# A change to a kernel

A Trainium2 kernel in raw Bass. Each change is traced through the code before it is run; then its result is given, and at the end why.

## The reference

~~~python
import numpy as np
import jax
import jax.numpy as jnp
def _softmax(x, axis=-1):
    return jax.nn.softmax(x, axis=axis)
def _gelu(x):
    return jax.nn.gelu(x, approximate=True)
def _silu(x):
    return jax.nn.silu(x)
def _sigmoid(x):
    return jax.nn.sigmoid(x)
def _layernorm(x, axis=-1, eps=1e-05):
    m = jnp.mean(x, axis=axis, keepdims=True)
    v = jnp.var(x, axis=axis, keepdims=True)
    return (x - m) / jnp.sqrt(v + eps)
def _scatter_add(tgt, idx, src, axis=0):
    return tgt.at[idx].add(src)
def _segment_sum(src, seg, n):
    return jax.ops.segment_sum(src, seg, n)
kernel_name = 'mk_adj_resnorm_d1_adj_r2_a5696c'
def setup_inputs(seed: int=0):
    np.random.seed(seed)
    _w = jnp.asarray
    def _rec_inputs():
        import jax
        import jax.numpy as jnp
        _gk = jax.random.key(seed)
        x = -0.0005207 + 1.001 * jax.random.normal(jax.random.fold_in(_gk, 1), (4096, 128), jnp.float32)
        _a = jax.random.bernoulli(jax.random.fold_in(_gk, 2), 0.000488281, (4096, 4096))
        _a = jnp.logical_or(_a, jnp.swapaxes(_a, -1, -2))
        _a = jnp.logical_or(_a, jnp.eye(4096, dtype=bool))
        _af = _a.astype(jnp.float32)
        _af = _af * jax.random.uniform(jax.random.fold_in(_gk, 3), (4096, 4096), jnp.float32, 0.05, 5.41998)
        adj = _af
        return (x, adj)
    x, adj = _rec_inputs()
    def _L0_gnn_setup():
        import jax, jax.numpy as jnp
        import numpy as np
        N = 4096
        C = 128
        key = jax.random.key(seed)
        k1, k2, k3 = jax.random.split(key, 3)
        x = jax.random.normal(k1, (N, C), dtype=jnp.float32)
        evals = jax.random.uniform(k2, (N,), dtype=jnp.float32)
        evecs = jax.random.normal(k3, (N, N), dtype=jnp.float32)
        t = jnp.ones((1,), dtype=jnp.float32)
        return {'x': x, 'evals': evals, 'evecs': evecs, 't': t}
    _L0_gnn_all = _L0_gnn_setup()
    _L0_gnn_in = {k: v for k, v in _L0_gnn_all.items() if k in ('evals', 't')}
    del _L0_gnn_all
    return {'x': x, 'adj': adj, 'L0_gnn_evals': _L0_gnn_in['evals'], 'L0_gnn_t': _L0_gnn_in['t']}
def reference(x, adj, L0_gnn_evals, L0_gnn_t):
    import jax
    import jax.numpy as jnp
    def _L0_gnn_ref(x, evals, evecs, t):
        import jax, jax.numpy as jnp
        import numpy as np
        N = 4096
        C = 128
        t_eff = jnp.clip(t[0], 1e-08, None)
        x_spec = jnp.einsum('nk,nc->kc', evecs, x)
        coefs = jnp.exp(-evals * t_eff)[:, None]
        out = jnp.einsum('nk,kc->nc', evecs, coefs * x_spec)
        return out
    x = _layernorm(x + _L0_gnn_ref(x, L0_gnn_evals, adj, L0_gnn_t), axis=-1)
    return x
_drawn_inputs = setup_inputs
def setup_inputs(seed=0):
    import zlib
    import numpy as np
    out = dict(_drawn_inputs(seed))
    spreads = {}
    factors = {}
    for name, (base, spread) in spreads.items():
        noise = np.random.default_rng([zlib.crc32(name.encode()), seed]).standard_normal(out[name].shape)
        drawn = base * np.exp(spread * noise) if base else spread * noise
        out[name] = jnp.asarray(drawn.astype(out[name].dtype))
    for name, factor in factors.items():
        out[name] = (out[name] * factor).astype(out[name].dtype)
    return out
~~~

## The kernel

This version passes the check below.

~~~python
from contextlib import ExitStack
import concourse.bass as bass
from concourse import mybir
F32 = mybir.dt.float32
F32R = mybir.dt.float32r
ALU = mybir.AluOpType
ACT = mybir.ActivationFunctionType
P = 128
Q = 32
W = 512
U = W // P
BUFFERS = 4
KEPT = 8
PASSING = 2
TURN = 16
EPS = 1e-5
T_MIN = 1e-8
def heat_layernorm(nc: bass.Bass, x: bass.AP, adj: bass.AP, evals: bass.AP, t: bass.AP, out: bass.AP):
    N, C = x.shape
    G = N // W
    B = N // W
    GROUPS = B * G
    TILES = GROUPS * U
    LAG = G + 1
    KT = N // P
    TURNS = (GROUPS - LAG) // TURN
    TT = TURN * U
    LEAD = LAG * U
    TAIL = TILES - LEAD
    assert C == P and N % W == 0 and TURN == 2 * G == 2 * KEPT and B % 2 == 0 and LAG % 2 == 1
    def rows(a, g):
        if g % 2 == 0:
            return a.rearrange("(g p u) c -> g p u c", p=P, u=U)[g]
        return a.rearrange("(g u p) c -> g p u c", p=P, u=U)[g]
    adj_by_quadrant = adj.rearrange("(g m r) k -> g r m k", r=Q, m=W // Q)
    with ExitStack() as ctx:
        def sb(name, shape, dt=F32):
            return ctx.enter_context(nc.sbuf_tensor(name, shape, dt))
        def sem(name):
            return ctx.enter_context(nc.semaphore(name))
        kept = sb("kept", [P, KEPT, U, W])
        passing = sb("passing", [P, PASSING, U, W])
        again = sb("again", [P, PASSING, W // Q, P])
        x_hi = sb("x_hi", [P, G, U, C], F32R)
        x_lo = sb("x_lo", [P, G, U, C], F32R)
        acc = sb("acc", [P, G, W])
        a_hi = sb("a_hi", [P, BUFFERS, W], F32R)
        a_lo = sb("a_lo", [P, BUFFERS, W], F32R)
        at_hi = sb("at_hi", [P, BUFFERS, W], F32R)
        at_lo = sb("at_lo", [P, BUFFERS, W], F32R)
        y_sb = sb("y_sb", [P, 2, W])
        s_hi = sb("s_hi", [P, 2, 2, U, C], F32R)
        s_lo = sb("s_lo", [P, 2, 2, U, C], F32R)
        ident = sb("ident", [P, P])
        evals_sb = sb("evals_sb", [KT, 2, P])
        t_sb = sb("t_sb", [KT, 1])
        neg_t = sb("neg_t", [KT, 1])
        coef_rows = sb("coef_rows", [KT, 2, P])
        coef = sb("coef", [P, 2, KT])
        eps_sb = sb("eps_sb", [P, 1])
        stats = sb("stats", [P, U, 6])
        mean_var = sb("mean_var", [P, 2, U, 2])
        std = sb("std", [P, 2, U])
        rstd = sb("rstd", [P, 2, U])
        shift = sb("shift", [P, 2, U])
        y_ps = ctx.enter_context(nc.psum_tensor("y_ps", [P, 2, W], F32))
        o_ps = ctx.enter_context(nc.psum_tensor("o_ps", [P, 2, W], F32))
        at_ps = ctx.enter_context(nc.psum_tensor("at_ps", [P, U, W], F32))
        x_loaded = [sem(f"x_loaded{g}") for g in range(G)]
        kept_loaded = [sem(f"kept_loaded{k}") for k in range(KEPT)]
        passing_loaded = [sem(f"passing_loaded{k}") for k in range(PASSING)]
        again_loaded = [sem(f"again_loaded{k}") for k in range(PASSING)]
        spectrum_loaded = sem("spectrum_loaded")
        out_stored = sem("out_stored")
        ident_zeroed = sem("ident_zeroed")
        ident_ready = sem("ident_ready")
        t_ready = sem("t_ready")
        eps_ready = sem("eps_ready")
        coef_rows_ready = sem("coef_rows_ready")
        coef_transposed = sem("coef_transposed")
        coef_ready = sem("coef_ready")
        x_hi_ready = sem("x_hi_ready")
        x_lo_ready = sem("x_lo_ready")
        x_transposed = sem("x_transposed")
        a_hi_ready = sem("a_hi_ready")
        a_lo_ready_dve = sem("a_lo_ready_dve")
        a_lo_ready_pool = sem("a_lo_ready_pool")
        first_done = sem("first_done")
        at_transposed = sem("at_transposed")
        at_turned = sem("at_turned")
        at_hi_ready = sem("at_hi_ready")
        at_lo_ready_dve = sem("at_lo_ready_dve")
        at_lo_ready_pool = sem("at_lo_ready_pool")
        second_done = sem("second_done")
        acc_written = sem("acc_written")
        y_copied = sem("y_copied")
        y_transposed = sem("y_transposed")
        s_scaled = sem("s_scaled")
        s_hi_ready = sem("s_hi_ready")
        s_ready = sem("s_ready")
        rows_transposed = sem("rows_transposed")
        stats_ready = sem("stats_ready")
        mean_var_ready = sem("mean_var_ready")
        std_ready = sem("std_ready")
        rstd_ready = sem("rstd_ready")
        shift_ready = sem("shift_ready")
        rows_ready = sem("rows_ready")
        def adj_tile(n):
            i = n // U
            return kept[:, i // 2 % KEPT, n % U] if i % 2 == 0 else passing[:, i // 2 % PASSING, n % U]
        def hi_order(j):
            if j * U <= TAIL:
                return [[j * U + u] for u in range(U)]
            return [[j * U + u, (j + 1) * U + u] if j % 2 == 0 else [] for u in range(U)]
        def hi_count(m):
            if m < TAIL + U:
                return m + 1
            return m // (2 * U) * (2 * U) + 2 * (m % U) + 1 + odd(m)
        def own(m):
            return m // U // 2 * U + m % U + 1
        def odd(m):
            return m // U % 2 == 1
        def on_pool(m):
            return m >= TAIL and odd(m)
        def pool_count(m):
            return sum(on_pool(k) for k in range(TAIL, m + 1))
        def turned_tile(m):
            return passing[:, (m // U // 2 + 1) % PASSING, m % U]
        def at_tile(m):
            return turned_tile(m) if on_pool(m) else at_ps[:, m % U]
        def at_hi_tile(m):
            return (a_hi if m >= TAIL and (m - TAIL) // BUFFERS % 2 == 0 else at_hi)[:, m % BUFFERS]
        def at_lo_tile(m):
            return (a_lo if m >= TAIL and (m - TAIL) // BUFFERS % 2 == 0 else at_lo)[:, m % BUFFERS]
        def finished(i):
            return i - LAG - 1 - (GROUPS - G)
        def s_made(i):
            return [(i // G - 1, i % G)] if i % G < 2 and G <= i <= GROUPS + 1 else []
        out_rows = [kept[:, 0:2].rearrange("p k u w -> p (k u) w")[:, g] for g in range(G)]
        block = ctx.enter_context(nc.Block())
        @block.sync
        def _(sp):
            def load_kept(i, turn=0):
                sp.dma_start(kept[:, i // 2 % KEPT], rows(adj, i % G)[:, :, bass.ts(turn * 2 + i // G, W)]
                             ).then_inc(kept_loaded[i // 2 % KEPT], 16)
            def load_passing(i, turn=0):
                sp.dma_start(passing[:, i // 2 % PASSING], rows(adj, i % G)[:, :, bass.ts(turn * 2 + i // G, W)]
                             ).then_inc(passing_loaded[i // 2 % PASSING], 16)
            def load_again(j, turn=0):
                for b in range(U):
                    columns = bass.ds(turn * (2 * W) + (j // G * W + b * P), P)
                    sp.dma_start(again[b * Q:(b + 1) * Q, j // 2 % PASSING], adj_by_quadrant[j % G, :, :, columns]
                                 ).then_inc(again_loaded[j // 2 % PASSING], 16)
            def step(i, turn=0):
                j = i - LAG
                if i % 2 == 1:
                    if 0 <= j and i + 7 < GROUPS:
                        sp.wait_ge(at_transposed, turn * (TT // 2) + own(j * U + U - 1))
                        load_kept(i + 7, turn)
                    if i + 4 < GROUPS:
                        sp.wait_ge(first_done, turn * TT + (i + 1) * U)
                        load_passing(i + 4, turn)
                elif 0 <= j and j + 4 < GROUPS:
                    sp.wait_ge(at_turned, turn * (TT // 2) + own(j * U + U - 1))
                    load_again(j + 4, turn)
            for i in range(LAG + 6):
                if i < G:
                    sp.dma_start(acc[:, i].rearrange("p (u c) -> p u c", u=U), rows(x, i)).then_inc(x_loaded[i], 16)
                if i % 2 == 0:
                    load_kept(i)
                elif i < 4:
                    load_passing(i)
                elif i <= LAG + 2:
                    step(i - 4)
                if i == LAG + 1:
                    load_again(1)
                if i == LAG + 3:
                    load_again(3)
            with sp.Fori(0, TURNS) as turn:
                for i in range(LAG, LAG + TURN):
                    step(i, turn)
            for i in range(LAG + TURNS * TURN, GROUPS + LAG):
                step(i)
            for g in range(G):
                sp.wait_ge(rows_ready, U * (g + 1))
                sp.dma_start(rows(out, g), out_rows[g].rearrange("p (u c) -> p u c", u=U)).then_inc(out_stored, 16)
            sp.wait_ge(out_stored, 16 * G)
        @block.gpsimd
        def _(pool):
            pool.memset(ident[:], 0.0).then_inc(ident_zeroed, 1)
            pool.wait_ge(ident_zeroed, 1)
            pool.affine_select(out=ident[:], in_=ident[:], compare_op=ALU.not_equal, fill=1.0, base=0,
                               pattern=[[-1, P]], channel_multiplier=1).then_inc(ident_ready, 1)
            pool.dma_start(evals_sb[:, 0], evals.rearrange("(k p) -> k p", p=P)).then_inc(spectrum_loaded, 16)
            for b in range(B):
                pool.dma_start(evals_sb[b * U:(b + 1) * U, 1].rearrange("k (b c) -> k b c", c=Q),
                              evals[b * W:(b + 1) * W].rearrange("(b k c) -> k b c", k=U, c=Q)
                              ).then_inc(spectrum_loaded, 16)
            pool.dma_start(t_sb[:], t.rearrange("(a b) -> a b", a=1).to_broadcast([KT, 1])).then_inc(spectrum_loaded, 16)
            def split_low(n, turn=0):
                pool.wait_ge(a_hi_ready, turn * TT + (n + 1))
                pool.tensor_tensor(a_lo[:, n % BUFFERS], adj_tile(n), a_hi[:, n % BUFFERS].bitcast(F32),
                                   ALU.subtract).then_inc(a_lo_ready_pool, 1)
            with pool.Fori(0, TURNS) as turn:
                for n in range(LEAD, LEAD + TT):
                    split_low(n, turn)
            for n in range(LEAD + TURNS * TT, TILES):
                split_low(n)
            for m in range(TAIL, TILES):
                if on_pool(m):
                    pool.wait_ge(at_hi_ready, hi_count(m))
                    pool.tensor_tensor(at_lo_tile(m), turned_tile(m), at_hi_tile(m).bitcast(F32),
                                       ALU.subtract).then_inc(at_lo_ready_pool, 1)
        @block.scalar
        def _(act):
            def split_x_high(g):
                act.wait_ge(x_loaded[g], 16)
                act.activation(x_hi[:, g], acc[:, g].rearrange("p (u c) -> p u c", u=U), ACT.Copy).then_inc(x_hi_ready, 1)
            def split_high(n, turn=0):
                i = n // U
                if n % U == 0 and i % 2 == 0:
                    act.wait_ge(kept_loaded[i // 2 % KEPT], turn * 16 + 16 * (i // 2 // KEPT + 1))
                if n % U == 0 and i % 2 == 1:
                    act.wait_ge(passing_loaded[i // 2 % PASSING],
                                turn * (16 * TURN // 2 // PASSING) + 16 * (i // 2 // PASSING + 1))
                if n >= BUFFERS:
                    act.wait_ge(first_done, turn * TT + (n + 1 - BUFFERS))
                act.activation(a_hi[:, n % BUFFERS], adj_tile(n), ACT.Copy).then_inc(a_hi_ready, 1)
            def split_high_transposed(m, turn=0):
                if odd(m):
                    act.wait_ge(at_turned, turn * (TT // 2) + own(m))
                    act.wait_ge(second_done, turn * TT + (m + 1 - (2 * BUFFERS if m >= TAIL else BUFFERS)))
                else:
                    act.wait_ge(at_transposed, turn * (TT // 2) + own(m))
                if TAIL <= m < TAIL + BUFFERS:
                    act.wait_ge(first_done, m + 1 - TAIL + TILES - BUFFERS)
                act.activation(at_hi_tile(m), at_tile(m), ACT.Copy).then_inc(at_hi_ready, 1)
            def copy_y(b, turn=0):
                act.wait_ge(first_done, turn * TT + G * U * (b + 1))
                if b >= 1:
                    act.wait_ge(s_ready, turn * 4 + 2 * b)
                act.activation(y_sb[:, 0], y_ps[:, b % 2], ACT.Copy).then_inc(y_copied, 1)
                act.activation(y_sb[:, 1].rearrange("p (k b c) -> p k b c", k=U, c=Q),
                               y_ps[:, b % 2].rearrange("p (b k c) -> p k b c", k=U, c=Q), ACT.Copy).then_inc(y_copied, 1)
            def split_s_high(b, order, turn=0):
                act.wait_ge(s_scaled, turn * 4 + (2 * b + order + 1))
                if b >= 2:
                    act.wait_ge(second_done, turn * TT + G * U * (b - 1))
                act.activation(s_hi[:, b % 2, order], y_sb[:, order].rearrange("p (u c) -> p u c", u=U), ACT.Copy).then_inc(s_hi_ready, 1)
            def deviation(g):
                act.wait_ge(mean_var_ready, g + 1)
                if g >= 2:
                    act.wait_ge(rstd_ready, g - 1)
                act.activation(std[:, g % 2], mean_var[:, g % 2, :, 1], ACT.Sqrt, bias=eps_sb[:]).then_inc(std_ready, 1)
            def normalise(g, u):
                act.wait_ge(shift_ready, g + 1)
                act.activation(out_rows[g][:, u * C:(u + 1) * C], y_ps[:, g % 2, u * C:(u + 1) * C], ACT.Identity,
                               scale=rstd[:, g % 2, u:u + 1], bias=shift[:, g % 2, u:u + 1]).then_inc(rows_ready, 1)
            def step(i, turn=0):
                j = i - LAG
                for u in range(U):
                    if i < GROUPS:
                        split_high(i * U + u, turn)
                    if u == 2 and i + 1 < G:
                        split_x_high(i + 1)
                    for b, order in s_made(i):
                        if order == 0 and u == 2:
                            copy_y(b, turn)
                    if j >= 0:
                        for m in hi_order(j)[u]:
                            split_high_transposed(m, turn)
                    for b, order in s_made(i - 1):
                        if u == 1:
                            split_s_high(b, order, turn)
                    if u == 1 and finished(i) >= 1:
                        deviation(finished(i) - 1)
                    if u == 3 and finished(i) >= 1:
                        normalise(finished(i) - 1, 0)
                    if u < 3 and finished(i) >= 2:
                        normalise(finished(i) - 2, u + 1)
            split_x_high(0)
            for g in range(G):
                step(g)
                act.wait_ge(x_transposed, g + 1)
                act.wait_ge(x_lo_ready, g + 1)
                act.activation(acc[:, g], at_ps[:, g % U], ACT.Copy).then_inc(acc_written, 1)
                if g == G - 2:
                    act.wait_ge(spectrum_loaded, 16 * (B + 2))
                    act.wait_ge(t_ready, 1)
                    act.activation(coef_rows[:], evals_sb[:], ACT.Exp, scale=neg_t[:]).then_inc(coef_rows_ready, 1)
            step(G)
            with act.Fori(0, TURNS) as turn:
                for i in range(LAG, LAG + TURN):
                    step(i, turn)
            act.wait_ge(eps_ready, 1)
            for i in range(LAG + TURNS * TURN, GROUPS + LAG):
                step(i)
            for u in range(1, U):
                normalise(G - 3, u)
            for g in (G - 2, G - 1):
                deviation(g)
                for u in range(U):
                    normalise(g, u)
        @block.vector
        def _(dve):
            dve.memset(eps_sb[:], EPS).then_inc(eps_ready, 1)
            def split_low(n):
                dve.wait_ge(a_hi_ready, n + 1)
                dve.tensor_tensor(a_lo[:, n % BUFFERS], adj_tile(n), a_hi[:, n % BUFFERS].bitcast(F32),
                                  ALU.subtract).then_inc(a_lo_ready_dve, 1)
            def split_x_low(g):
                dve.wait_ge(x_hi_ready, g + 1)
                dve.tensor_tensor(x_lo[:, g], acc[:, g].rearrange("p (u c) -> p u c", u=U),
                                  x_hi[:, g].bitcast(F32), ALU.subtract).then_inc(x_lo_ready, 1)
            def turn_tile(m, turn=0):
                j = m // U
                if m % U == 0:
                    dve.wait_ge(again_loaded[j // 2 % PASSING],
                                turn * (16 * U * TURN // 2 // PASSING) + 16 * U * (j // 2 // PASSING + 1))
                if not on_pool(m):
                    dve.wait_ge(at_lo_ready_dve, turn * TT + (m - U + 1))
                elif m < TAIL + 4 * U:
                    dve.wait_ge(first_done, TILES - (2 * U if m < TAIL + 2 * U else 0))
                else:
                    dve.wait_ge(at_lo_ready_pool, pool_count(m - 4 * U))
                k = m % U
                dve.transpose(at_tile(m).rearrange("p (m r) -> p m r", r=Q),
                              again[:, j // 2 % PASSING, :, k * Q:(k + 1) * Q]).then_inc(at_turned, 1)
            def split_low_transposed(m, turn=0):
                dve.wait_ge(at_hi_ready, turn * TT + hi_count(m))
                dve.tensor_tensor(at_lo_tile(m), at_tile(m),
                                  at_hi_tile(m).bitcast(F32), ALU.subtract).then_inc(at_lo_ready_dve, 1)
            def accumulate(j, turn=0):
                dve.wait_ge(second_done, turn * TT + U * (j + 1))
                dve.tensor_tensor(acc[:, j % G], o_ps[:, j % 2], acc[:, j % G], ALU.add).then_inc(acc_written, 1)
            def scale_s(b, order, turn=0):
                dve.wait_ge(y_transposed, turn * 4 + (2 * b + order + 1))
                c = coef[:, order, bass.ds(turn * (2 * U) + b * U, U)].unsqueeze(2).to_broadcast([P, U, C])
                dve.tensor_tensor(y_sb[:, order].rearrange("p (u c) -> p u c", u=U),
                                  y_ps[:, b % 2].rearrange("p (u c) -> p u c", u=U), c, ALU.mult).then_inc(s_scaled, 1)
            def split_s_low(b, order, turn=0):
                dve.wait_ge(s_hi_ready, turn * 4 + (2 * b + order + 1))
                dve.tensor_tensor(s_lo[:, b % 2, order], y_sb[:, order].rearrange("p (u c) -> p u c", u=U),
                                  s_hi[:, b % 2, order].bitcast(F32), ALU.subtract).then_inc(s_ready, 1)
            def statistics(g):
                dve.wait_ge(rows_transposed, g + 1)
                for u in range(U):
                    dve.bn_stats(stats[:, u], y_ps[:, g % 2, u * C:(u + 1) * C]).then_inc(stats_ready, 1)
                dve.wait_ge(stats_ready, U * (g + 1))
                if g >= 2:
                    dve.wait_ge(std_ready, g - 1)
                for u in range(U):
                    last = dve.bn_aggr(mean_var[:, g % 2, u], stats[:, u])
                last.then_inc(mean_var_ready, 1)
            def shift_and_scale(g):
                dve.wait_ge(std_ready, g + 1)
                if g >= 2:
                    dve.wait_ge(rows_ready, U * (g - 1))
                dve.reciprocal(rstd[:, g % 2], std[:, g % 2]).then_inc(rstd_ready, 1)
                dve.wait_ge(rstd_ready, g + 1)
                dve.scalar_tensor_tensor(shift[:, g % 2], mean_var[:, g % 2, :, 0], -1.0, rstd[:, g % 2],
                                         ALU.mult, ALU.mult).then_inc(shift_ready, 1)
            def tile_step(i, u, turn=0):
                j = i - LAG
                m = j * U + u
                for b, order in s_made(i):
                    if u == 3:
                        scale_s(b, order, turn)
                for b, order in s_made(i - 1):
                    if u == 0:
                        split_s_low(b, order, turn)
                if u == 0 and finished(i) >= 1:
                    shift_and_scale(finished(i) - 1)
                if u == 3 and finished(i) >= 0:
                    statistics(finished(i))
                ahead = 4 if m + 4 < TAIL + U else 8
                if j >= 0 and m + ahead < TILES and odd(m + ahead):
                    turn_tile(m + ahead, turn)
                if j >= 0 and m + 2 < TILES and not on_pool(m + 2):
                    split_low_transposed(m + 2, turn)
            def step(i, turn=0):
                for u in range(1, U):
                    tile_step(i, u, turn)
                tile_step(i + 1, 0, turn)
                if i >= LAG:
                    accumulate(i - LAG, turn)
            split_x_low(0)
            for n in range(LEAD):
                split_low(n)
                if n % U == 2 and n // U + 1 < G:
                    split_x_low(n // U + 1)
                if n == (G - 2) * U:
                    dve.wait_ge(spectrum_loaded, 16 * (B + 2))
                    dve.tensor_scalar(neg_t[:], t_sb[:], T_MIN, -1.0, ALU.max, ALU.mult).then_inc(t_ready, 1)
                if n == (G - 1) * U:
                    dve.wait_ge(coef_transposed, 1)
                    dve.tensor_copy(coef[:].rearrange("p o k -> p (o k)"), o_ps[:, 0, 0:2 * KT]).then_inc(coef_ready, 1)
            dve.wait_ge(coef_ready, 1)
            for u in range(U):
                tile_step(G, u)
            split_low_transposed(0)
            split_low_transposed(1)
            tile_step(LAG, 0)
            with dve.Fori(0, TURNS) as turn:
                for i in range(LAG, LAG + TURN):
                    step(i, turn)
            for i in range(LAG + TURNS * TURN, GROUPS + LAG):
                step(i)
            statistics(G - 1)
            shift_and_scale(G - 1)
        @block.tensor
        def _(pe):
            pe.wait_ge(ident_ready, 1)
            def transpose_tiles(m):
                for u in range(U):
                    last = pe.transpose(at_ps[:, m % U, u * P:(u + 1) * P],
                                        kept[:, m // U // 2 % KEPT, u, m % U * P:(m % U + 1) * P], ident[:])
                last.then_inc(at_transposed, 1)
            def first_product(n, turn=0):
                i, y = n // U, y_ps[:, n // U // G % 2]
                g, u = i % G, n % U
                first, end = g == 0 and u == 0, g == G - 1 and u == U - 1
                hi, lo = a_hi[:, n % BUFFERS], a_lo[:, n % BUFFERS]
                pe.wait_ge(a_hi_ready, turn * TT + (n + 1))
                if first and i // G >= 2:
                    pe.wait_ge(s_scaled, turn * 4 + 2 * (i // G - 1))
                pe.matmul(y, x_hi[:, g, u], hi, start=first, stop=False)
                pe.matmul(y, x_lo[:, g, u], hi, start=False, stop=False)
                if n < LEAD:
                    pe.wait_ge(a_lo_ready_dve, n + 1)
                else:
                    pe.wait_ge(a_lo_ready_pool, turn * TT + (n + 1 - LEAD))
                pe.matmul(y, x_hi[:, g, u], lo, start=False, stop=end).then_inc(first_done, 1)
            def second_product(m, turn=0):
                j, k, o = m // U, m % U, o_ps[:, m // U % 2]
                s_h, s_l = s_hi[:, j // G % 2, j % 2, k], s_lo[:, j // G % 2, j % 2, k]
                hi, lo = at_hi_tile(m), at_lo_tile(m)
                if k == 0:
                    if j % G < 2:
                        pe.wait_ge(s_ready, turn * 4 + (2 * (j // G) + j % G + 1))
                    pe.wait_ge(acc_written, turn * TURN + (G + j - 1))
                pe.wait_ge(at_hi_ready, turn * TT + hi_count(m))
                pe.matmul(o, s_h, hi, start=k == 0, stop=False)
                pe.matmul(o, s_l, hi, start=False, stop=False)
                if on_pool(m):
                    pe.wait_ge(at_lo_ready_pool, pool_count(m))
                elif m >= TAIL:
                    pe.wait_ge(at_lo_ready_dve, m + 1 - pool_count(m))
                else:
                    pe.wait_ge(at_lo_ready_dve, turn * TT + (m + 1))
                pe.matmul(o, s_h, lo, start=False, stop=k == U - 1).then_inc(second_done, 1)
            def transpose_y(b, order, turn=0):
                pe.wait_ge(y_copied, turn * 4 + 2 * (b + 1))
                if order == 1:
                    pe.wait_ge(s_scaled, turn * 4 + (2 * b + 1))
                for k in range(U):
                    last = pe.transpose(y_ps[:, b % 2, k * C:(k + 1) * C], y_sb[:, order, k * P:(k + 1) * P], ident[:])
                last.then_inc(y_transposed, 1)
            def transpose_rows(g):
                pe.wait_ge(acc_written, GROUPS + g + 1)
                if g >= 2:
                    pe.wait_ge(rows_ready, U * (g - 1))
                for u in range(U):
                    last = pe.transpose(y_ps[:, g % 2, u * C:(u + 1) * C], acc[:, g, u * P:(u + 1) * P], ident[:])
                last.then_inc(rows_transposed, 1)
            def transpose_x(g):
                pe.wait_ge(x_loaded[g], 16)
                if g >= U:
                    pe.wait_ge(acc_written, g - U + 1)
                for u in range(U):
                    last = pe.transpose(at_ps[:, g % U, u * P:(u + 1) * P], acc[:, g, u * C:(u + 1) * C], ident[:])
                last.then_inc(x_transposed, 1)
            def step(i, turn=0):
                j = i - LAG
                for u in range(U):
                    m = j * U + u
                    if j >= 0 and m + 3 < TILES and not odd(m + 3):
                        transpose_tiles(m + 3)
                    if i < GROUPS:
                        first_product(i * U + u, turn)
                    if u == 2 and i + 1 < G:
                        transpose_x(i + 1)
                    for b, order in s_made(i):
                        if u == 1:
                            transpose_y(b, order, turn)
                    if j >= 0:
                        second_product(m, turn)
                    if u == 1 and finished(i) >= 0:
                        transpose_rows(finished(i))
            transpose_x(0)
            for g in range(G):
                pe.wait_ge(x_lo_ready, g + 1)
                step(g)
                if g == G - 2:
                    pe.wait_ge(coef_rows_ready, 1)
                    for order in range(2):
                        last = pe.transpose(o_ps[:, 0, order * KT:(order + 1) * KT], coef_rows[:, order],
                                            ident[0:KT, 0:KT])
                    last.then_inc(coef_transposed, 1)
            step(G)
            pe.wait_ge(acc_written, G)
            for m in range(3):
                transpose_tiles(m)
            with pe.Fori(0, TURNS) as turn:
                for i in range(LAG, LAG + TURN):
                    step(i, turn)
            for i in range(LAG + TURNS * TURN, GROUPS + LAG):
                step(i)
            transpose_rows(G - 1)
def kernel(x, adj, L0_gnn_evals, L0_gnn_t):
    import numpy as np
    from concourse import bacc
    from concourse.bass_utils import run_bass_kernel_spmd
    nc = bacc.Bacc("TRN2", target_bir_lowering=False, num_devices=1)
    given = {"x": x, "adj": adj, "evals": L0_gnn_evals, "t": L0_gnn_t}
    arrays = {name: np.ascontiguousarray(a) for name, a in given.items()}
    ins = [nc.dram_tensor(name, a.shape, mybir.dt.from_np(a.dtype), kind="ExternalInput").ap()
           for name, a in arrays.items()]
    out = nc.dram_tensor("out", arrays["x"].shape, F32, kind="ExternalOutput").ap()
    heat_layernorm(nc, *ins, out)
    return run_bass_kernel_spmd(nc, [arrays], core_ids=[0]).results[0]["out"]
~~~

## The check

Each version is built for the chip and then run in the instruction-level simulator with its race detector on. The run must end, and the outputs must be finite and agree with the reference within bounds. A version can fail by a data race, a semaphore race, a deadlock, NaN or inf, wrong values, a read of memory that it has not written, or a refusal by the build. The simulator fills memory that was never written with NaN and refuses most reads of bytes that still belong to an earlier tile. The race detector takes semaphore waits and drains, with what follows from them, as order. Queue order serves between TensorE's matmuls and transposes, except in the row-tile case below; on another engine it does not order a compute instruction's write after an earlier compute instruction's read, whatever the distance. It also counts as data races, when nothing orders them, two engines on one PSUM bank and 32-partition quadrant, reads included; two matmuls from different row tiles of one tiling mode into one bank and quadrant; and two Pool instructions in which different Q7 cores both read or both write the same 16 partitions, the cores being counted from each operand's start partition. A wait on an engine's compute instruction covers its earlier compute instructions. Most reads of SBUF or PSUM bytes last written under another tensor's name are refused, padding included.

## Change 1, to the kernel above

~~~diff
--- before.py
+++ after.py
@@ -105,6 +105,7 @@
         rstd_ready = sem("rstd_ready")
         shift_ready = sem("shift_ready")
         rows_ready = sem("rows_ready")
+        rows_ready_dve = sem("rows_ready_dve")
         def adj_tile(n):
             i = n // U
             return kept[:, i // 2 % KEPT, n % U] if i % 2 == 0 else passing[:, i // 2 % PASSING, n % U]
@@ -136,6 +137,9 @@
             return i - LAG - 1 - (GROUPS - G)
         def s_made(i):
             return [(i // G - 1, i % G)] if i % G < 2 and G <= i <= GROUPS + 1 else []
+        def rows_ps(g, u):
+            bank = at_ps[:, 0] if g == G - 1 and u >= U // 2 else y_ps[:, g % 2]
+            return bank[:, u * C:(u + 1) * C]
         out_rows = [kept[:, 0:2].rearrange("p k u w -> p (k u) w")[:, g] for g in range(G)]
         block = ctx.enter_context(nc.Block())
         @block.sync
@@ -181,10 +185,15 @@
                     step(i, turn)
             for i in range(LAG + TURNS * TURN, GROUPS + LAG):
                 step(i)
-            for g in range(G):
+            for g in range(G - 1):
                 sp.wait_ge(rows_ready, U * (g + 1))
                 sp.dma_start(rows(out, g), out_rows[g].rearrange("p (u c) -> p u c", u=U)).then_inc(out_stored, 16)
-            sp.wait_ge(out_stored, 16 * G)
+            last_rows = out_rows[G - 1].rearrange("p (u c) -> p u c", u=U)
+            sp.wait_ge(rows_ready, U * G - U // 2)
+            sp.dma_start(rows(out, G - 1)[:, :U // 2], last_rows[:, :U // 2]).then_inc(out_stored, 16)
+            sp.wait_ge(rows_ready_dve, U // 2)
+            sp.dma_start(rows(out, G - 1)[:, U // 2:], last_rows[:, U // 2:]).then_inc(out_stored, 16)
+            sp.wait_ge(out_stored, 16 * (G + 1))
         @block.gpsimd
         def _(pool):
             pool.memset(ident[:], 0.0).then_inc(ident_zeroed, 1)
@@ -254,7 +263,7 @@
                 act.activation(std[:, g % 2], mean_var[:, g % 2, :, 1], ACT.Sqrt, bias=eps_sb[:]).then_inc(std_ready, 1)
             def normalise(g, u):
                 act.wait_ge(shift_ready, g + 1)
-                act.activation(out_rows[g][:, u * C:(u + 1) * C], y_ps[:, g % 2, u * C:(u + 1) * C], ACT.Identity,
+                act.activation(out_rows[g][:, u * C:(u + 1) * C], rows_ps(g, u), ACT.Identity,
                                scale=rstd[:, g % 2, u:u + 1], bias=shift[:, g % 2, u:u + 1]).then_inc(rows_ready, 1)
             def step(i, turn=0):
                 j = i - LAG
@@ -299,7 +308,7 @@
                 normalise(G - 3, u)
             for g in (G - 2, G - 1):
                 deviation(g)
-                for u in range(U):
+                for u in range(U if g < G - 1 else U // 2):
                     normalise(g, u)
         @block.vector
         def _(dve):
@@ -332,6 +341,11 @@
                                   at_hi_tile(m).bitcast(F32), ALU.subtract).then_inc(at_lo_ready_dve, 1)
             def accumulate(j, turn=0):
                 dve.wait_ge(second_done, turn * TT + U * (j + 1))
+                if j == GROUPS - 1:
+                    for half in (slice(0, W // 2), slice(W // 2, W)):
+                        dve.tensor_tensor(acc[:, j % G, half], o_ps[:, j % 2, half], acc[:, j % G, half],
+                                          ALU.add).then_inc(acc_written, 1)
+                    return
                 dve.tensor_tensor(acc[:, j % G], o_ps[:, j % 2], acc[:, j % G], ALU.add).then_inc(acc_written, 1)
             def scale_s(b, order, turn=0):
                 dve.wait_ge(y_transposed, turn * 4 + (2 * b + order + 1))
@@ -345,7 +359,9 @@
             def statistics(g):
                 dve.wait_ge(rows_transposed, g + 1)
                 for u in range(U):
-                    dve.bn_stats(stats[:, u], y_ps[:, g % 2, u * C:(u + 1) * C]).then_inc(stats_ready, 1)
+                    if g == G - 1 and u == U // 2:
+                        dve.wait_ge(rows_transposed, G + 1)
+                    dve.bn_stats(stats[:, u], rows_ps(g, u)).then_inc(stats_ready, 1)
                 dve.wait_ge(stats_ready, U * (g + 1))
                 if g >= 2:
                     dve.wait_ge(std_ready, g - 1)
@@ -381,7 +397,8 @@
             def step(i, turn=0):
                 for u in range(1, U):
                     tile_step(i, u, turn)
-                tile_step(i + 1, 0, turn)
+                if i < GROUPS + LAG - 1:
+                    tile_step(i + 1, 0, turn)
                 if i >= LAG:
                     accumulate(i - LAG, turn)
             split_x_low(0)
@@ -406,8 +423,14 @@
                     step(i, turn)
             for i in range(LAG + TURNS * TURN, GROUPS + LAG):
                 step(i)
+            tile_step(GROUPS + LAG, 0)
             statistics(G - 1)
             shift_and_scale(G - 1)
+            dve.wait_ge(shift_ready, G)
+            for u in range(U // 2, U):
+                dve.tensor_scalar(out_rows[G - 1][:, u * C:(u + 1) * C], rows_ps(G - 1, u),
+                                  rstd[:, (G - 1) % 2, u:u + 1], shift[:, (G - 1) % 2, u:u + 1],
+                                  ALU.mult, ALU.add).then_inc(rows_ready_dve, 1)
         @block.tensor
         def _(pe):
             pe.wait_ge(ident_ready, 1)
@@ -461,7 +484,10 @@
                 if g >= 2:
                     pe.wait_ge(rows_ready, U * (g - 1))
                 for u in range(U):
-                    last = pe.transpose(y_ps[:, g % 2, u * C:(u + 1) * C], acc[:, g, u * P:(u + 1) * P], ident[:])
+                    if g == G - 1 and u == U // 2:
+                        last.then_inc(rows_transposed, 1)
+                        pe.wait_ge(acc_written, GROUPS + G + 1)
+                    last = pe.transpose(rows_ps(g, u), acc[:, g, u * P:(u + 1) * P], ident[:])
                 last.then_inc(rows_transposed, 1)
             def transpose_x(g):
                 pe.wait_ge(x_loaded[g], 16)
~~~

### Trace

1. The diff, hunk by hunk. Constants: N=4096, G=B=8, GROUPS=64, U=4, TILES=256, LAG=9, TURNS=3, LEAD=36, TAIL=220.
- New semaphore `rows_ready_dve`.
- `rows_ps(g, u)`: for g=7, u=2,3 it gives `at_ps[:, 0]` columns 256..511; otherwise `y_ps[:, g % 2]`.
- Sync: the store of group 7 is split into two DMAs; the final wait is 16·9.
- Scalar `normalise` reads `rows_ps`; group 7 gets only u=0,1.
- Vector `accumulate(63)` is split into two halves, with two increments of `acc_written`.
- `statistics(7)` gets a wait `rows_transposed >= 9` before u=2.
- `tile_step(73, 0)` moves after `accumulate(63)`.
- Vector normalises u=2,3 of group 7 with `tensor_scalar`.
- Tensor `transpose_rows(7)` is split, with an extra increment and an extra wait.

2. Counts of `acc_written`. The scalar prologue gives 8, and `accumulate(j)` brings it to 9+j. Check against the old wait: `GROUPS + g + 1` for g=7 is 72, and j=63 gives 72. After the change, half one gives 72 and half two gives 73. `transpose_rows(7)` waits for 72, then reads `acc[:, 7, 0:256]` for u=0,1, which is half one. It waits for `GROUPS + G + 1` = 73 before u=2,3. In the loop j runs 0..15 in Python terms, so `j == 63` fires only in the tail (i=72). The largest wait in `second_product` is G+63−1 = 70, unaffected. The counts agree.

3. Vector's half-two add writes `acc[:, 7, 256:512]` while the transposes read columns 0..255. These are disjoint SBUF bytes. The add reads bank `o_ps[:, 1]`, while TensorE writes `y_ps[:, 1]`, a different bank. TensorE's last write to `o_ps[:, 1]` is covered by `second_done >= 256`.

4. `rows_transposed`: groups 0..6 give 7. At u=2 of group 7, `last` is the u=1 transpose, which has no increment yet, and it receives one, giving 8. The u=3 transpose gives 9. `statistics(7)` waits for 8, reads `y_ps[:, 1, 0:256]`, then waits for 9 and reads `at_ps[:, 0, 256:512]`. While Vector reads `y_ps[:, 1]`, TensorE writes `at_ps[:, 0]`, which is another bank since `at_ps` is [P, 4, 512] fp32, one 2 KiB bank per index. No TensorE write to `y_ps[:, 1]` follows.

5. Are earlier users of `at_ps[:, 0]` finished before the new transposes write it? The bank is used by tiles with m%4=0 and not `on_pool`. For m ≥ 220, odd groups use `passing`. The last user is m=248 (group 62). Its readers are Scalar's `split_high_transposed(248)` and Vector's `split_low_transposed(248)`.
- `second_product(248)` waits `at_hi_ready >= hi_count(248)`. This is 248 + 0 + 1 + 0 = 249. In `hi_order(62)` the pair [248, 252] is first, and 248 copies precede it, so 249 is that copy.
- It also waits `at_lo_ready_dve >= 249 − pool_count(248)`. The pool tiles up to 248 are groups 55, 57, 59 and 61, 16 tiles, so the value is 233, which is the count of Vector's low split for m=248.
Both waits sit on TensorE's queue before `transpose_rows(7)`, so both reads are complete. In addition, the `acc_written >= 73` wait covers all earlier Vector instructions. TensorE's own earlier writes to that bank are ordered by its queue.

6. Moving `tile_step(73, 0)`. With j=64 and m=256, no `turn_tile` or low split fires. `s_made(72)` and `s_made(73)` are empty since i > 65. `finished(73)` = 73−10−56 = 7, so only `shift_and_scale(6)` moves. The new Vector tail is: step 72 with `statistics(6)` at u=3, `accumulate(63)`, `shift_and_scale(6)`, `statistics(7)`, `shift_and_scale(7)`.
Can this form a cycle? `accumulate(63)` needs `second_done >= 256`. TensorE's step 72 contains `transpose_rows(6)`, which waits `acc_written >= 71` (j=62, done at the end of step 71) and `rows_ready >= 20` (group 4). Neither depends on `shift_and_scale(6)`. `shift_and_scale(6)` waits `std_ready >= 7` and `rows_ready >= 20`. Scalar's tail runs `normalise(5, 1..3)`, then `deviation(6)`, which needs `mean_var_ready >= 7` from `statistics(6)` and `rstd_ready >= 5`. All are met. `transpose_rows(7)` waits `rows_ready >= 24`, group 5 complete, which needs `shift_ready >= 6` from `tile_step(72, 0)`, emitted in step 71 since 71 < 72. No cycle forms. Inside the loop i ≤ 24, so the new guard is always true there.

7. Neighbours of the moved block. `shift_and_scale(6)` writes `rstd[:, 0]` and `shift[:, 0]` after `rows_ready >= 20`, which covers Scalar's reads for group 4. It reads `mean_var[:, 0]`, ordered through `std_ready >= 7`. The half adds touch neither buffer. `statistics(7)` rewrites `stats`, which `bn_aggr` of group 6 read. That aggregate incremented `mean_var_ready`, `deviation(6)` waited on it, and Vector waits `std_ready >= 7` before `statistics(7)`, so the write is ordered.

8. The new `tensor_scalar` ops. The scalars `rstd[:, 1, u]` and `shift[:, 1, u]` were written by Vector itself. The Trainium skill, page "VectorE: DVE Perf Modes", warns that a same-engine read-after-write of a per-partition scalar is stale without a semaphore. `dve.wait_ge(shift_ready, G)` supplies one: value 8 is the shift of group 7, and `rstd_ready >= 8` was waited just before it. The operands are one PSUM tensor input, two fp32 pointer scalars in SBUF and an SBUF output, which Vector may use. The result is x·rstd + (−mean·rstd), the same as Scalar's scale and bias.

9. Bank sharing at the end. Scalar's `normalise(7, 0..1)` reads `y_ps[:, 1]` after `shift_ready >= 8`, which covers Vector's `bn_stats` reads of that bank. Vector then reads only `at_ps[:, 0]`. Scalar's last read of `at_ps[:, 0]` (m=248) precedes the transposes by step 5, which precede Vector's reads through `rows_transposed >= 9`. The Trainium skill, page "PSUM — Partial Sum Buffer", counts two engines reading one bank and quadrant as a collision; here the two engines are on separate banks.

10. Destination `out_rows[7]` is `kept[:, 1, 3]`, and Vector writes its columns 256..511. The last load of slot 1 is group 50 (50//2 % 8 = 1). Its readers are Scalar's `split_high`, Pool's `split_low` for n=203, and TensorE's `transpose_tiles` for m=200..203. The first two are waited by `first_product(203)`. All precede later TensorE work that Vector waits on through `second_done >= 256`. The load itself is ordered through `kept_loaded` and the same chain. The tensor name stays `kept`.

11. Stores. `rows_ready` ends at 28 + 2 = 30, and the wait is `U * G - U // 2` = 30. `rows_ready_dve` reaches 2 and is waited at 2. `rows(out, 7)` uses "(g u p)", so the u slices are disjoint DRAM rows, shape [128, 2, 128] on both sides. Seven plus two DMAs give 144 = 16·9. No other wait needs `rows_ready` above 28; `shift_and_scale(7)` needs 24.

12. Weighing. Every new count is reached exactly, and no unordered access was found. The riskiest new access is the TensorE write into `at_ps[:, 0]`, closed by the `at_hi_ready` and `at_lo_ready_dve` waits of `second_product(248)` and by `pe.wait_ge(acc_written, GROUPS + G + 1)`. The version is expected to pass.

Verdict before the run: it passes the check (chance of passing: 90 in 100).

### Result

The version passed the check.

## Why change 1 passed

A near version failed with a data race:

~~~text
PsumBankConflict: PSUM bank conflict (core 0): Activation READ(y_ps) and the earlier DVE READ(y_ps) both use PSUM bank 1, partitions 0-31, and nothing orders them: the earlier instruction is DVE instruction #589 and engine Activation is only synchronized with DVE instructions through #587.
[cut]
~~~

From that version to this one (the hunks that bear on the fault; 2 others are left out):

~~~diff
--- before.py
+++ after.py
@@ -138,4 +138,7 @@
         def s_made(i):
             return [(i // G - 1, i % G)] if i % G < 2 and G <= i <= GROUPS + 1 else []
+        def rows_ps(g, u):
+            bank = at_ps[:, 0] if g == G - 1 and u >= U // 2 else y_ps[:, g % 2]
+            return bank[:, u * C:(u + 1) * C]
         out_rows = [kept[:, 0:2].rearrange("p k u w -> p (k u) w")[:, g] for g in range(G)]
         block = ctx.enter_context(nc.Block())
@@ -261,5 +264,5 @@
             def normalise(g, u):
                 act.wait_ge(shift_ready, g + 1)
-                act.activation(out_rows[g][:, u * C:(u + 1) * C], y_ps[:, g % 2, u * C:(u + 1) * C], ACT.Identity,
+                act.activation(out_rows[g][:, u * C:(u + 1) * C], rows_ps(g, u), ACT.Identity,
                                scale=rstd[:, g % 2, u:u + 1], bias=shift[:, g % 2, u:u + 1]).then_inc(rows_ready, 1)
             def step(i, turn=0):
@@ -419,5 +429,5 @@
             dve.wait_ge(shift_ready, G)
             for u in range(U // 2, U):
-                dve.tensor_scalar(out_rows[G - 1][:, u * C:(u + 1) * C], y_ps[:, (G - 1) % 2, u * C:(u + 1) * C],
+                dve.tensor_scalar(out_rows[G - 1][:, u * C:(u + 1) * C], rows_ps(G - 1, u),
                                   rstd[:, (G - 1) % 2, u:u + 1], shift[:, (G - 1) % 2, u:u + 1],
                                   ALU.mult, ALU.add).then_inc(rows_ready_dve, 1)
@@ -475,5 +485,8 @@
                     pe.wait_ge(rows_ready, U * (g - 1))
                 for u in range(U):
-                    last = pe.transpose(y_ps[:, g % 2, u * C:(u + 1) * C], acc[:, g, u * P:(u + 1) * P], ident[:])
+                    if g == G - 1 and u == U // 2:
+                        last.then_inc(rows_transposed, 1)
+                        pe.wait_ge(acc_written, GROUPS + G + 1)
+                    last = pe.transpose(rows_ps(g, u), acc[:, g, u * P:(u + 1) * P], ident[:])
                 last.then_inc(rows_transposed, 1)
             def transpose_x(g):
~~~

The change lets two engines normalise the last group at once: Scalar takes u=0,1 and Vector takes u=2,3. Both begin after `shift_ready` reaches 8, and nothing orders them against each other after that. The PSUM bank is therefore the weak place. The check counts two engines on one bank and quadrant as a race, reads included. The Trainium skill, page "PSUM — Partial Sum Buffer", states the same and adds that disjoint columns still collide.

The line that keeps it right is `bank = at_ps[:, 0] if g == G - 1 and u >= U // 2 else y_ps[:, g % 2]`. Scalar reads `y_ps[:, 1]`, and Vector's `tensor_scalar` reads `at_ps[:, 0]`.

In the near version that `tensor_scalar` read `y_ps[:, (G - 1) % 2, u * C:(u + 1) * C]`, the bank that `normalise` reads for g=7. The message reports an Activation read and a DVE read of `y_ps` in bank 1, with Activation synchronized through #587 and the DVE read at #589. The pair is likely `normalise` of group 7 and one of the two `tensor_scalar` ops, which follow the instruction that increments `shift_ready`. The earlier kernel was safe because Scalar alone normalised, after `act.wait_ge(shift_ready, g + 1)` covered Vector's `bn_stats` reads.

On a chip. No chip run of this version is shown, and a pass in the simulator leaves that open.

The trace in hindsight. Step 9 decided it: after `shift_ready >= 8`, Scalar reads `y_ps[:, 1]` and Vector reads only `at_ps[:, 0]`. Step 5 cleared the earlier readers of that bank, with counts 249 and 233 that recount correctly.

Step 6 holds on a recount: `finished(73)` is 7, so only `shift_and_scale(6)` moves, and inside the loop i ≤ 24. The recount finds no wrong number elsewhere. 

The result settles that the builder accepts Vector's `tensor_scalar` with one PSUM input and two SBUF pointer scalars, which step 8 argued from operand rules.

To carry over. When work on one PSUM result is split between Scalar and Vector to run at once, check that the two read different banks or quadrants, since disjoint columns of one bank still conflict. Then check that the borrowed bank's earlier readers are waited for before TensorE writes it.
